# A change to a kernel

A Trainium2 kernel in raw Bass. Each change is traced through the code before it is run; then its result is given, and at the end why.

## The inputs

The reference program's inputs, by name, type and shape:

~~~text
L0_attn_X: float32 [4, 1024, 128]
L0_attn_Wq: float32 [128, 1024]
L0_attn_Wk: float32 [128, 1024]
L0_attn_Wv: float32 [128, 1024]
L0_attn_Wpost: float32 [1024, 128]
L0_ffn_router_w: float32 [8, 128]
L0_ffn_w1: float32 [8, 128, 256]
L0_ffn_w2: float32 [8, 256, 128]
L0_c: float32 [4, 128]
L0_wmod: float32 [128, 768]
L1_attn_Wq: float32 [128, 128]
L1_attn_Wk: float32 [128, 128]
L1_attn_Wv: float32 [128, 128]
L1_attn_Wo: float32 [128, 128]
L1_ffn_gate_w: float32 [8, 128]
L1_ffn_w1: float32 [8, 128, 128]
L1_ffn_b1: float32 [8, 128]
L1_ffn_w2: float32 [8, 128, 128]
L1_ffn_b2: float32 [8, 128]
L1_ffn_w3: float32 [8, 128, 128]
L1_ffn_b3: float32 [8, 128]
L1_ffn_sw1: float32 [256, 128]
L1_ffn_sw2: float32 [256, 128]
L1_ffn_sw3: float32 [128, 256]
L1_c: float32 [4, 128]
L1_wmod: float32 [128, 768]
L2_attn_wq: float32 [128, 32]
L2_attn_bq: float32 [32]
L2_attn_wqc: float32 [32, 0]
L2_attn_bqc: float32 [0]
L2_attn_wqr: float32 [128, 128]
L2_attn_bqr: float32 [128]
L2_attn_wkv: float32 [128, 32]
L2_attn_bkv: float32 [32]
L2_attn_wkr: float32 [128, 128]
L2_attn_bkr: float32 [128]
L2_attn_wkc: float32 [32, 0]
L2_attn_bkc: float32 [0]
L2_attn_wv: float32 [32, 128]
L2_attn_bv: float32 [128]
L2_attn_wo: float32 [128, 128]
L2_attn_bo: float32 [128]
L2_ffn_ln_gamma: float32 [128]
L2_ffn_ln_beta: float32 [128]
L2_ffn_abel_w: float32 [128, 128]
L2_ffn_abel_b: float32 [128]
L2_ffn_moe_gate_w: float32 [128, 8]
L2_ffn_moe_gate_b: float32 [8]
L2_ffn_ew1: float32 [8, 128, 256]
L2_ffn_eb1: float32 [8, 256]
L2_ffn_ew2: float32 [8, 256, 128]
L2_ffn_eb2: float32 [8, 128]
L2_ffn_gens: float32 [3, 128, 128]
L2_ffn_gc_w: float32 [256, 1]
L2_ffn_gc_b: float32 [1]
L2_c: float32 [4, 128]
L2_wmod: float32 [128, 768]
L3_attn_Wq_w: float32 [128, 128]
L3_attn_Wq_b: float32 [128]
L3_attn_Wk_w: float32 [128, 128]
L3_attn_Wk_b: float32 [128]
L3_attn_Wv_w: float32 [128, 128]
L3_attn_Wv_b: float32 [128]
L3_attn_Wo_w: float32 [128, 128]
L3_attn_Wo_b: float32 [128]
L3_attn_Ww_w: float32 [16, 128]
L3_attn_Ww_b: float32 [16]
L3_attn_Wr_w: float32 [16, 128]
L3_attn_Wr_b: float32 [16]
L3_ffn_gate_w: float32 [8, 128]
L3_ffn_gate_b: float32 [8]
L3_ffn_w1: float32 [8, 512, 128]
L3_ffn_b1: float32 [8, 512]
L3_ffn_w2: float32 [8, 128, 512]
L3_ffn_b2: float32 [8, 128]
L3_c: float32 [4, 128]
L3_wmod: float32 [128, 768]
~~~

## The kernel

This version passes the check below. Parts that the changes do not touch are left out, as marked.

~~~python
from contextlib import ExitStack
import concourse.bass as bass
from concourse import mybir
F32 = mybir.dt.float32
F32R = mybir.dt.float32r
BF16 = mybir.dt.bfloat16
I32 = mybir.dt.int32
U32 = mybir.dt.uint32
ALU = mybir.AluOpType
ACT = mybir.ActivationFunctionType
AX = mybir.AxisListType.X
P = 128
BATCH = 4
SEQ = 1024
TILES = SEQ // P
# ... lines 16 to 22 left out
SHIFT_A, SCALE_A, GATE_A, SHIFT_B, SCALE_B, GATE_B = range(6)
# ... lines 24 to 27 left out
def load_and_modulation(nc, t, sem, d):
# ... lines 29 to 33 left out
    with ExitStack() as ctx:
# ... lines 35 to 41 left out
        scales = t.MOD[:, :, SCALE_A:SCALE_B + 1:3, :]
        with nc.Block() as block:
            @block.sync
            def _(sp):
                sp.dma_start(cT[:], d["c_T"]).then_inc(s_c, 16)
                for l in range(LAYERS):
                    sp.dma_start(wmod[:, l, :], d[f"L{l}_wmod"]).then_inc(s_c, 16)
                for b in range(BATCH):
                    sp.dma_start(t.X[:, b * TILES:(b + 1) * TILES, :],
                                 d["L0_attn_X"][b].rearrange("(i p) f -> p i f", p=P)).then_inc(s_once, 16)
                sp.dma_start(t.ident[:], d["ident"]).then_inc(s_once, 16)
                sp.wait_ge(s_once, 16 * (BATCH + 1))
            @block.scalar
            def _(act):
                act.wait_ge(s_c, 16 * (1 + LAYERS))
                act.activation(cs[:], cT[:], ACT.Silu).then_inc(s_silu, 1)
            @block.tensor
            def _(pe):
                pe.wait_ge(s_c, 16 * (1 + LAYERS))
                pe.wait_ge(s_silu, 1)
                for l in range(LAYERS):
                    for j in range(6):
                        mm = pe.matmul(mod_ps[:, (l * 6 + j) * BATCH:(l * 6 + j + 1) * BATCH],
                                       wmod[:, l, j * P:(j + 1) * P], cs[:, l * BATCH:(l + 1) * BATCH],
                                       start=True, stop=True)
                mm.then_inc(s_mm, 1)
            @block.vector
            def _(dve):
                dve.wait_ge(s_mm, 1)
                dve.tensor_copy(t.MOD[:], mod_ps.rearrange("p (l j b) -> p l j b", l=LAYERS, j=6)).then_inc(s_v, 1)
                dve.wait_ge(s_v, 1)
                dve.tensor_scalar(scales, scales, 1.0, None, ALU.add).then_inc(s_v, 1)
                dve.tensor_scalar(sign[:], gates, 0.0, 2.0, ALU.is_ge, ALU.mult).then_inc(s_v, 1)
                dve.scalar_tensor_tensor(size[:], gates, -1.0, gates, ALU.mult, ALU.max).then_inc(s_v, 1)
                dve.wait_ge(s_v, 4)
                dve.tensor_scalar(sign[:], sign[:], -1.0, None, ALU.add).then_inc(s_v, 1)
# ... lines 78 to 84 stand in the diff
    s_add = sem(f"{name}_res_added")
    s_st, s_mv = sem(f"{name}_ln_statistics"), sem(f"{name}_ln_mean_variance")
    s_var, s_v = sem(f"{name}_ln_variance"), sem(f"{name}_ln_vector_steps")
    s_sd = sem(f"{name}_ln_deviation")
    s_xn = sem(f"{name}_ln_normalised")
    s_tr = sem(f"{name}_ln_transposed")
    s_ht = sem(f"{name}_ln_modulated")
    half = TILES // 2
    STEPS = 6
    with ExitStack() as ctx:
        xn = t.YT[:].rearrange("p (i f) -> p i f", f=P)
        st = ctx.enter_context(nc.sbuf_tensor(f"{name}_st", [P, NT, 6], F32))
        mv = ctx.enter_context(nc.sbuf_tensor(f"{name}_mv", [P, NT, 2], F32))
        sc = ctx.enter_context(nc.sbuf_tensor(f"{name}_sc", [P, 5, NT], F32))
        VAR, SD, RS, SQR, TMP = range(5)
        with nc.Block() as block:
            if load is not None:
# ... lines 102 to 107 stand in the diff
                    if add:
                        for c in (2 * b, 2 * b + 1):
                            dve.wait_ge(s_yt, c + 1)
                            x = t.X[:, c * half:(c + 1) * half, :]
                            dve.tensor_tensor(x, t.PS[:, c % 4, :].rearrange("p (i f) -> p i f", f=P), x,
                                              ALU.add).then_inc(s_add, 1)
                        dve.wait_ge(s_add, 2 * b + 2)
                    for i in range(b * TILES, (b + 1) * TILES):
                        dve.bn_stats(st[:, i, :], t.X[:, i, :]).then_inc(s_st, 1)
                def mean_variance(b):
                    dve.wait_ge(s_st, (b + 1) * TILES)
                    for i in range(b * TILES, (b + 1) * TILES):
                        dve.bn_aggr(mv[:, i, :], st[:, i, :]).then_inc(s_mv, 1)
                    dve.wait_ge(s_mv, (b + 1) * TILES)
                    tl = slice(b * TILES, (b + 1) * TILES)
                    dve.tensor_scalar(sc[:, VAR, tl], mv[:, tl, 1], EPS, None, ALU.add).then_inc(s_var, 1)
                def normalise(b):
                    tl = slice(b * TILES, (b + 1) * TILES)
# ... lines 126 to 138 left out
                    for i in range(b * TILES, (b + 1) * TILES):
                        dve.tensor_scalar(xn[:, i, :], t.X[:, i, :], sc[:, SQR, i:i + 1], sc[:, RS, i:i + 1],
# ... lines 141 to 148 left out
            def _(act):
                def modulate(b):
                    for c in (2 * b, 2 * b + 1):
                        act.wait_ge(s_tr, c + 1)
                        act.activation(t.HT[:, c * CH:(c + 1) * CH], t.PS[:, 4 + c % 4, :], ACT.Identity,
                                       bias=t.MOD[:, layer, shift, b:b + 1],
                                       scale=t.MOD[:, layer, scale, b:b + 1]).then_inc(s_ht, 1)
                for b in range(BATCH):
                    act.wait_ge(s_var, b + 1)
                    tl = slice(b * TILES, (b + 1) * TILES)
                    act.activation(sc[:, SD, tl], sc[:, VAR, tl], ACT.Sqrt).then_inc(s_sd, 1)
                    if b > 1:
                        modulate(b - 2)
                modulate(BATCH - 2)
                modulate(BATCH - 1)
            @block.tensor
            def _(pe):
                def turn_back(b):
                    for c in (2 * b, 2 * b + 1):
                        if c >= 4:
                            pe.wait_ge(s_add, c - 3)
                        for i in range(half):
                            mm = pe.transpose(t.PS[:, c % 4, i * P:(i + 1) * P],
                                              t.YT[:, (c * half + i) * P:(c * half + i + 1) * P], t.ident[:])
                        mm.then_inc(s_yt, 1)
                def turn(b):
                    for c in (2 * b, 2 * b + 1):
                        pe.wait_ge(s_xn, (c + 1) * half)
                        if c >= 4:
                            pe.wait_ge(s_ht, c - 3)
                        for i in range(half):
                            mm = pe.transpose(t.PS[:, 4 + c % 4, i * P:(i + 1) * P], xn[:, c * half + i, :], t.ident[:])
# ... lines 181 to 191 left out
def route(nc, t, sem, name, src, router, bias, kind):
# ... lines 193 to 199 left out
    with ExitStack() as ctx:
# ... lines 201 to 210 left out
        with nc.Block() as block:
            @block.tensor
            def _(pe):
                for i in range(NT):
                    mm = pe.matmul(logits_ps[:, i, :], src[:, i * P:(i + 1) * P], router, start=True, stop=True)
                mm.then_inc(s_lg, 1)
                pe.wait_ge(s_parts, 1)
                for b in range(BATCH):
                    for i in range(TILES):
                        mm = pe.transpose(gt_ps[b][0:GATE_ROWS, i * P:(i + 1) * P],
                                          g[:, b * TILES + i].rearrange("p k e -> p (k e)"), t.ident_bf[:])
                    mm.then_inc(s_tr, 1)
            @block.scalar
            def _(act):
                if kind == SOFTMAX_TOP2:
                    act.wait_ge(s_v, 3)
                    act.activation(lg[:], lg[:], ACT.Exp).then_inc(s_e, 1)
                if kind == TOP2_SOFTMAX:
                    act.wait_ge(s_v, 3)
                    act.activation(ratio[:], ratio[:], ACT.Exp).then_inc(s_e, 1)
                for b in range(BATCH):
                    act.wait_ge(s_tr, b + 1)
                    act.activation(t.GT[0:GATE_ROWS, b * SEQ:(b + 1) * SEQ], gt_ps[b][0:GATE_ROWS, 0:SEQ],
                                   ACT.Copy).then_inc(s_gt, 1)
            @block.vector
            def _(dve):
# ... lines 237 to 243 left out
                if bias is None:
# ... lines 245 to 290 left out
def experts(nc, t, sem, name, src, acc, hid, w1_d, w2_d, b1_d, b2_d, act_fn, gate_at):
    parts = hid // (2 * P)
    units = 2 * NCH
    n_w = 2 if b1_d is None else 4
# ... lines 295 to 304 left out
    with ExitStack() as ctx:
# ... lines 306 to 318 left out
        with nc.Block() as block:
            @block.sync
            def _(sp):
                def load(e, k):
                    sp.dma_start(w1[k][:], w1_d[bass.ds(e, 1)].rearrange("a p f -> p (a f)")).then_inc(s_w[k], 16)
                    sp.dma_start(w2[k][:], w2_d[bass.ds(e, 1)].rearrange("a (j p) f -> p (a j) f", p=P)).then_inc(s_w[k], 16)
                    if b1_d is not None:
                        sp.dma_start(b1[k][:], b1_d[bass.ds(e, 1)].rearrange("a p j -> p (a j)")).then_inc(s_w[k], 16)
                        sp.dma_start(b2[k][:], b2_d[bass.ds(e, 1)].rearrange("a p o -> p (a o)")).then_inc(s_w[k], 16)
                for k in range(2):
                    load(k, k)
                with sp.Fori(0, EXPERTS // 2 - 1) as i:
                    for k in range(2):
                        sp.wait_ge(s_y, (2 * i + k + 1) * NCH * parts + 2)
                        sp.sem_inc(s_free, 1)
                        sp.wait_ge(s_t, (2 * i + k + 1) * NCH + 2)
                        load(2 * i + 2 + k, k)
            @block.tensor
            def _(pe):
                def up(i, u, part):
                    k, c, n = u // NCH, u % NCH, u * parts + part
                    if c == 0 and part == 0:
                        pe.wait_ge(s_w[k], 16 * n_w * (i + 1))
                    pe.wait_ge(s_h, i * units * parts + n + 1)
# ... lines 343 to 352 left out
                def down(i, u, part):
                    k, n = u // NCH, u * parts + part
                    pe.wait_ge(s_h, i * units * parts + n + 3)
# ... lines 356 to 362 left out
                with pe.Fori(0, EXPERTS // 2) as i:
                    steps = [(u, part) for u in range(units) for part in range(parts)]
# ... lines 365 to 372 left out
            def _(act):
                act.sem_inc(s_g, 2)
                with act.Fori(0, EXPERTS // 2) as i:
                    for u in range(units):
                        k = u // NCH
                        for part in range(parts):
                            n = u * parts + part
                            act.wait_ge(s_up, i * units * parts + n + 1)
                            if act_fn is None:
                                act.wait_ge(s_h, i * units * parts + n + 1)
                                act.activation(relu[:, n % 2], up_ps[n % 2], ACT.Relu).then_inc(s_relu, 1)
                            else:
                                act.wait_ge(s_y, i * units * parts + n + 1)
# ... lines 386 to 395 left out
            def _(dve):
# ... lines 397 to 399 left out
                def square(i, u, part):
                    n = u * parts + part
                    dve.wait_ge(s_relu, i * units * parts + n + 1)
                    dve.wait_ge(s_y, i * units * parts + n + 1)
                    dve.scalar_tensor_tensor(h[:, n % 2], up_ps[n % 2], 0.0, relu[:, n % 2], ALU.max,
                                             ALU.mult).then_inc(s_h, 1)
                def weigh(i, u):
                    dve.wait_ge(s_y, i * units * parts + (u + 1) * parts + 2)
                    dve.wait_ge(s_g, i * units + u + 3)
                    dve.wait_ge(s_a, i * units + u + 1)
                    if b2_d is None:
# ... lines 411 to 414 left out
                with dve.Fori(0, EXPERTS // 2) as i:
                    for u in range(units):
                        for part in range(parts):
                            if act_fn is None:
# ... lines 419 to 423 left out
            def _(pool):
                pool.memset(acc[:], 0.0).then_inc(s_a, 2)
                with pool.Fori(0, EXPERTS // 2) as i:
                    for u in range(units):
                        c = u % NCH
                        pool.wait_ge(s_t, i * units + u + 3)
                        pool.wait_ge(s_a, i * units + u + 2)
                        part = acc[:, c * CH:(c + 1) * CH]
                        pool.tensor_tensor(part, part, gated[:, u % 2], ALU.add).then_inc(s_a, 1)
def gate_in_place(nc, t, sem, name, layer, gate):
    s = sem(f"{name}_gate_applied")
    with nc.Block() as block:
        @block.vector
        def _(dve):
            for b in range(BATCH):
                y = t.YT[:, b * SEQ:(b + 1) * SEQ]
                dve.tensor_scalar(y, y, t.MOD[:, layer, gate, b:b + 1], None, ALU.mult).then_inc(s, 1)
            dve.wait_ge(s, BATCH)
def open_gates(nc, t, sem, name, d, ctx, router, bias=None, norm=None):
# ... lines 443 to 448 left out
    with nc.sbuf_tensor(f"{name}_sel_f32", [P, 2 * EXPERTS, P], F32) as sel:
        def load(sp):
# ... lines 451 to 453 left out
            if bias is not None:
                sp.dma_start(bias_sb[:], bias.broadcast_to((P, EXPERTS))).then_inc(s, 16)
        if norm is not None:
            norm(load)
        with nc.Block() as block:
            if norm is None:
                @block.sync
                def _(sp):
                    load(sp)
            @block.gpsimd
            def _(pool):
                pool.memset(t.GT[:], 0.0).then_inc(s_c, 1)
                pool.wait_ge(s_c, 1)
            @block.vector
            def _(dve):
                dve.wait_ge(s, 48 if bias is None else 64)
                dve.tensor_copy(t.ident_bf[:], t.ident[:]).then_inc(s_k, 1)
                dve.tensor_copy(t.Sel[:], sel[:]).then_inc(s_k, 1)
                dve.wait_ge(s_k, 2)
    return router_sb[:], None if bias is None else bias_sb[:]
def ffn0(nc, t, sem, d):
    with ExitStack() as ctx:
        router, _ = open_gates(nc, t, sem, "f0", d, ctx, d["L0_router"],
                               norm=lambda load: norm_transpose(nc, t, sem, "f0", 0, SHIFT_B, SCALE_B, load))
# ... lines 478 to 480 left out
def ffn3(nc, t, sem, d, out):
# ... lines 482 to 502 left out
    with ExitStack() as ctx:
# ... lines 504 to 511 left out
        before = table[:, 0:P]
# ... lines 513 to 538 left out
        def load(sp):
# ... lines 540 to 552 left out
        norm_transpose(nc, t, sem, NAME, 3, SHIFT_B, SCALE_B, load)
        with nc.Block() as block:
            @block.sync
            def _(sp):
# ... lines 557 to 569 left out
                half = TILES // 2
                for c in range(NCH):
                    b, r = c // 2, c % 2 * (SEQ // 2)
                    sp.wait_ge(s_ad, c + 1)
                    sp.dma_start(out[b, r:r + SEQ // 2].rearrange("(i p) f -> p i f", p=P),
                                 t.X[:, c * half:(c + 1) * half, :]).then_inc(s_out, 16)
                sp.wait_ge(s_out, 16 * NCH)
            @block.gpsimd
            def _(pool):
                pool.wait_ge(s_rc, NCH)
                pool.wait_ge(s_sl, 1)
                pool.wait_ge(s_z, 16)
                for i in range(NT):
                    pool.indirect_dma_start(xs, bass.IndirectOffsetOnAxis(ap=slot[:, i:i + 1], axis=0),
                                            rows[:, i, :], None).then_inc(s_sc, 16)
                pool.wait_ge(s_rt, NCH)
                for k in range(2):
                    pool.wait_ge(s_ys[k], 16 * ((USED + 1 - k) // 2))
                for i in range(NT):
                    pool.indirect_dma_start(back[:, i, :], None, ys,
                                            bass.IndirectOffsetOnAxis(ap=slot[:, i:i + 1], axis=0)
                                            ).then_inc(s_gt[i // TILES], 16)
# ... lines 592 to 695 left out
            def _(dve):
# ... lines 697 to 772 left out
                half = TILES // 2
                for b in range(BATCH):
                    dve.wait_ge(s_gt[b], 16 * TILES)
                    for c in (2 * b, 2 * b + 1):
                        part = back[:, c * half:(c + 1) * half, :]
                        dve.tensor_tensor(part, part, gate[:, b, :].unsqueeze(1).broadcast_to([P, half, P]),
                                          ALU.mult).then_inc(s_ga, 1)
                    for c in (2 * b, 2 * b + 1):
                        dve.wait_ge(s_ga, c + 1)
                        x = t.X[:, c * half:(c + 1) * half, :]
                        dve.tensor_tensor(x, back[:, c * half:(c + 1) * half, :], x, ALU.add).then_inc(s_ad, 1)
def glu_experts(nc, t, sem, name, src, acc, w_d, b_d):
# ... lines 785 to 795 left out
    with ExitStack() as ctx:
# ... lines 797 to 805 left out
        with nc.Block() as block:
            @block.sync
            def _(sp):
                def load(e, k):
                    sp.dma_start(w[k][:], w_d[bass.ds(e, 1)].rearrange("a p j f -> p (a j) f")).then_inc(s_w[k], 16)
                    sp.dma_start(bias[k][:], b_d[bass.ds(e, 1)].rearrange("a p j -> p (a j)")).then_inc(s_w[k], 16)
                for k in range(2):
                    load(k, k)
                with sp.Fori(0, EXPERTS // 2 - 1) as i:
                    for k in range(2):
                        sp.wait_ge(s_y, (2 * i + k + 1) * NCH + 2)
                        sp.wait_ge(s_t, (2 * i + k + 1) * NCH + 2)
                        load(2 * i + 2 + k, k)
# ... lines 819 to 900 left out
            def _(pool):
                pool.memset(acc[:], 0.0).then_inc(s_a, 2)
                with pool.Fori(0, EXPERTS // 2) as i:
                    for u in range(units):
                        c = u % NCH
                        pool.wait_ge(s_t, i * units + u + 3)
                        pool.wait_ge(s_a, i * units + u + 2)
                        part = acc[:, c * CH:(c + 1) * CH]
                        pool.tensor_tensor(part, part, prod[:, u % 2], ALU.add).then_inc(s_a, 1)
# ... lines 910 to 924 left out
            def _(sp):
                sp.dma_start(w[:], d["L1_shared"]).then_inc(s_w, 16)
# ... lines 927 to 950 left out
            def _(act):
                for c in range(NCH):
                    act.wait_ge(s_u1, c + 1)
                    if c >= 2:
                        act.wait_ge(s_m, c - 1)
                    act.activation(silu[:, c % 2], u1[c % 2], ACT.Silu).then_inc(s_si, 1)
            @block.vector
            def _(dve):
                def add(c):
                    dve.wait_ge(s_y, c + 1)
                    part = acc[:, c * CH:(c + 1) * CH]
                    dve.tensor_tensor(part, y[c % 2], part, ALU.add).then_inc(s_a, 1)
                for c in range(NCH):
                    dve.wait_ge(s_u2, c + 1)
                    dve.wait_ge(s_si, c + 1)
                    if c >= 2:
                        dve.wait_ge(s_y, c - 1)
                    dve.tensor_tensor(m[:, c % 2], u2, silu[:, c % 2], ALU.mult).then_inc(s_m, 1)
                    if c:
                        add(c - 1)
                add(NCH - 1)
def ffn1(nc, t, sem, d):
    with ExitStack() as ctx:
        router, _ = open_gates(nc, t, sem, "f1", d, ctx, d["L1_router"],
                               norm=lambda load: norm_transpose(nc, t, sem, "f1", 1, SHIFT_B, SCALE_B, load))
# ... lines 976 to 1002 left out
            def _(sp):
                sp.dma_start(b1[:], d["L2_gens"]).then_inc(s_in, 16)
                sp.dma_start(table[:], d["expm_table"]).then_inc(s_in, 16)
# ... lines 1006 to 1087 left out
def norm_features(nc, t, sem, xn, d):
# ... lines 1089 to 1091 left out
    with ExitStack() as ctx:
# ... lines 1093 to 1098 left out
        with nc.Block() as block:
            @block.sync
            def _(sp):
                sp.dma_start(affine[:], d["L2_norm"]).then_inc(s_in, 16)
            @block.tensor
            def _(pe):
                def variances(c):
                    pe.wait_ge(s_sq, c + 1)
                    if c >= 2:
                        pe.wait_ge(s_v, 6 * (c - 2) + 1)
                    pe.matmul(var_ps[c % 2], ones[:], sq[:, c % 2], start=True, stop=True).then_inc(s_var, 1)
                pe.wait_ge(s_one, 1)
                for c in range(NCH):
                    if c >= 2:
                        pe.wait_ge(s_c, c - 1)
                    pe.matmul(mean_ps[c % 2], ones[:], t.HT[:, c * CH:(c + 1) * CH],
                              start=True, stop=True).then_inc(s_mean, 1)
                    if c:
                        variances(c - 1)
                variances(NCH - 1)
            @block.scalar
            def _(act):
                def roots(c):
                    act.wait_ge(s_v, 6 * c + 1)
                    act.activation(sd[:, c % 2], var[:, c % 2], ACT.Sqrt).then_inc(s_sd, 1)
                for c in range(NCH):
                    act.wait_ge(s_c, c + 1)
                    if c >= 2:
                        act.wait_ge(s_var, c - 1)
                    act.activation(sq[:, c % 2], xn[:, c * CH:(c + 1) * CH], ACT.Square).then_inc(s_sq, 1)
                    if c:
                        roots(c - 1)
                roots(NCH - 1)
            @block.vector
            def _(dve):
# ... lines 1134 to 1139 left out
                def centre(c):
                    dve.wait_ge(s_mean, c + 1)
                    part = slice(c * CH, (c + 1) * CH)
# ... lines 1143 to 1163 left out
def mix(nc, t, sem, xn, d):
# ... lines 1165 to 1167 left out
    with ExitStack() as ctx:
# ... lines 1169 to 1173 left out
        with nc.Block() as block:
            @block.sync
            def _(sp):
                sp.dma_start(wa[:], d["L2_abel_w"]).then_inc(s_in, 16)
                sp.dma_start(ba[:], d["L2_abel_b"]).then_inc(s_in, 16)
                sp.dma_start(mw[:], d["L2_mix_w"]).then_inc(s_in, 16)
                sp.dma_start(mb[:], d["L2_mix_b"].broadcast_to((P, 1))).then_inc(s_in, 16)
            @block.tensor
            def _(pe):
# ... lines 1183 to 1191 left out
                for c in range(NCH):
                    part = slice(c * CH, (c + 1) * CH)
# ... lines 1194 to 1202 left out
            def _(act):
                def gates(c):
                    act.wait_ge(s_z, c + 1)
                    if c >= 2:
                        act.wait_ge(s_v, 3 * (c - 1))
                    act.activation(g[:, c % 2], t.PS[:, 4 + c % 2, :], ACT.Sigmoid, bias=mb[:, 0:1]).then_inc(s_g, 1)
                act.wait_ge(s_in, 64)
                for c in range(NCH):
                    act.wait_ge(s_p, c + 1)
                    if c >= 2:
                        act.wait_ge(s_v, 3 * (c - 1))
                    act.activation(abel[:, c % 2], t.PS[:, c % 2, :], ACT.Gelu, bias=ba[:, 0:1]).then_inc(s_a, 1)
                    if c:
                        gates(c - 1)
                gates(NCH - 1)
            @block.vector
            def _(dve):
# ... lines 1220 to 1225 left out
                for c in range(NCH):
                    k = c % 2
                    part = slice(c * CH, (c + 1) * CH)
# ... lines 1229 to 1242 left out
def ffn2(nc, t, sem, d):
    with ExitStack() as ctx:
        xn = ctx.enter_context(nc.sbuf_tensor("f2_xn", [P, TOK], F32))
        t.C = ctx.enter_context(nc.sbuf_tensor("expm_C", [P, P], F32))
        norm_transpose(nc, t, sem, "f2", 2, SHIFT_B, SCALE_B)
# ... lines 1248 to 1254 left out
HEADS = 16
HD = P // HEADS
def attention3(nc, t, sem, d):
# ... lines 1258 to 1263 left out
    with ExitStack() as ctx:
# ... lines 1265 to 1275 left out
        def load(sp):
# ... lines 1277 to 1280 left out
        norm_transpose(nc, t, sem, "a3", 3, SHIFT_A, SCALE_A, load)
        with nc.Block() as block:
            @block.tensor
            def _(pe):
# ... lines 1285 to 1290 left out
                for s in range(BATCH):
                    pe.wait_ge(s_o, s + 1)
                    for half in range(2):
                        c = 2 * s + half
                        if c >= 2:
                            pe.wait_ge(s_ot, c - 1)
                        for i in range(4):
                            j = 4 * half + i
                            mm = pe.transpose(t.PS[:, 4 + half, i * P:(i + 1) * P],
                                              o[:, s % 2, j * P:(j + 1) * P], t.ident[:])
                        mm.then_inc(s_tr, 1)
                    for half in range(2):
                        c = 2 * s + half
# ... lines 1304 to 1306 left out
                        pe.matmul(t.PS[:, 6 + half, :], wo[:], ot[:, c * CH:(c + 1) * CH], start=True,
                                  stop=True).then_inc(s_y, 1)
            @block.scalar
            def _(act):
                act.wait_ge(s_v, 1)
                act.activation(nrm[:], n2[:], ACT.Sqrt).then_inc(s_act, 1)
                act.activation(qkv[:, :, W:COLS], qkv[:, :, W:COLS], ACT.Sigmoid).then_inc(s_act, 1)
                for c in range(NCH):
                    act.wait_ge(s_tr, c + 1)
                    act.activation(ot[:, c * CH:(c + 1) * CH], t.PS[:, 4 + c % 2, :], ACT.Copy).then_inc(s_ot, 1)
            @block.vector
            def _(dve):
# ... lines 1319 to 1331 left out
                for half, buf in ((0, prod), (1, sv)):
                    tl = slice(half * NT // 2, (half + 1) * NT // 2)
                    sq = buf[:].rearrange("p a b -> p (a b)").rearrange("p (i f) -> p i f", f=2 * P)
                    dve.tensor_tensor(sq, qkv[:, tl, Q:V], qkv[:, tl, Q:V], ALU.mult).then_inc(s_s, 1)
                for half, buf in ((0, prod), (1, sv)):
                    tl = slice(half * NT // 2, (half + 1) * NT // 2)
                    sq = buf[:].rearrange("p a b -> p (a b)").rearrange("p (i f) -> p i f", f=2 * P)
                    dve.wait_ge(s_s, half + 1)
# ... lines 1340 to 1352 left out
                def finish(s):
# ... lines 1354 to 1358 left out
                    tl = slice(s * TILES, (s + 1) * TILES)
# ... lines 1360 to 1388 left out
            def _(pool):
                FIRST, EACH = 9, 3
                for s in range(BATCH):
                    pool.wait_ge(s_s, s + 3)
                    pool.wait_ge(s_v, FIRST + 2 + EACH * s)
                    pool.tensor_tensor(sv[:].rearrange("p s (h e) -> p (s h) e", e=HD),
                                       qkv[:, :, V:W].rearrange("p i (h e) -> p i h e", e=HD),
                                       bcast(score[:], HD), ALU.mult).then_inc(s_sv, 1)
def causal_attention(nc, t, sem, name, layer, w_d, rows, rope_d, bias_d, down_d, scale):
    J, GROUPS = 4, HEADS // 4
    ITS = BATCH * GROUPS
    STEPS = 12
    LAG, RING, STACKS = 2, 4, 3
    ROWS, K9 = 64, HD + 1
    WIDTH = [512, 384, 256, 128, 512, 512, 512, 512, 512, 384, 256, 128]
    biased = bias_d is not None
    def keys_of(s):
        return (0, s) if s < 4 else (1, s - 4)
    def tile_of(s):
        if s < 4:
            return 3 - s, 0, 0
        return (s, 0, 2) if s < 8 else (15 - s, CH, 3)
    def masked(s):
        return s < 4 or s >= 8
    def halved(s):
        return WIDTH[s] > CH // 2 and s not in (0, 4)
    events = []
    def prologue(b, k):
        if k < 4:
            events.append(("R", b, k // 2, k % 2))
        elif k == 4:
            if biased:
                events.extend([("D", b, 0), ("D", b, 1)])
            events.append(("G", b))
        elif k < 7:
# ... lines 1424 to 1430 stand in the diff
            for p in range(2):
                events.append(("Q", it, s, p))
                if x >= 0 and (p == 0 or halved(x % STEPS)):
                    events.append(("W", x, p))
            if s in (3, STEPS - 1) and it + 1 < ITS:
                events.append(("M", it + 1, int(s > 3)))
            if x >= 0:
                if x % STEPS in (3, STEPS - 1):
                    events.append(("A", 2 * (x // STEPS) + int(x % STEPS == STEPS - 1)))
            if x >= 1 and (x - 1) % STEPS in (3, STEPS - 1):
                events.append(("H", 2 * ((x - 1) // STEPS) + int((x - 1) % STEPS == STEPS - 1)))
            if s == 0 and it >= 0:
# ... lines 1443 to 1454 stand in the diff
                events.append(("O", b - 1, s - 5))
            if it >= 0 and g == 0 and b > 0 and s in (7, 8):
                events.append(("Y", b - 1, s - 7))
    for x in (ITS * STEPS - 2, ITS * STEPS - 1):
        events.extend([("W", x, p) for p in range(2) if p == 0 or halved(x % STEPS)])
    events.append(("A", 2 * ITS - 1))
    events.append(("H", 2 * ITS - 1))
    events += [("O", BATCH - 1, c) for c in range(2)] + [("Y", BATCH - 1, c) for c in range(2)]
    at_s, at_t = {}, {}
    ns = nt = 0
    for e in events:
        if e[0] == "Q":
            if e[1] + 1 < ITS:
                at_s["S", e[1] + 1, e[2], e[3]] = ns
                ns += 1
            if e[1] >= 0:
                for j in (2 * e[3], 2 * e[3] + 1):
                    at_t["T", e[1], e[2], j] = nt
# ... lines 1473 to 1479 left out
    s_in, s_cst, s_ones = sem(f"{name}_loaded"), sem(f"{name}_constants"), sem(f"{name}_ones_set")
# ... lines 1481 to 1488 left out
    s_sp = sem(f"{name}_parts_written")
# ... lines 1490 to 1492 left out
    with ExitStack() as ctx:
        def sb(n, s, dt=F32):
            return ctx.enter_context(nc.sbuf_tensor(f"{name}_{n}", s, dt))
        split = nc.dram_tensor(f"{name}_split", [2, 2, 2 * GROUPS, 2, 2 * HD, SEQ], F32, kind="Internal").ap()
# ... lines 1497 to 1502 left out
        mask = sb("mask", [P, P])
        qs, ks = sb("qs", [P, STACKS, 2, SEQ], F32R), sb("ks", [P, STACKS, 2, SEQ], F32R)
        vst = sb("vst", [P, 2, TILES, HEADS * K9 + ROWS - K9])
        probs = sb("p", [P, RING, J, CH])
        nm, nms = sb("nmax", [P, 2, 5, J, 4]), sb("nmaxs", [P, 2, 2, 2, 2, 2, 4], F32R)
        nmt = sb("nmaxt", [8 * J, 2, P], F32R)
        at, rec = sb("at", [P, CH]), sb("rec", [P, 2, 4, J])
        o, o_t = sb("o", [P, 2, TILES, P]), sb("ot", [P, SEQ])
        pair_ps = [t.PS[:, 2 * k:2 * k + 2, :] for k in range(2)]
        bank_ps = [t.PS[:, 4 + k, :] for k in range(3)]
        at_ps = t.PS[:, 7, :]
        def load(sp):
            sp.dma_start(w[:], w_d).then_inc(s_in, 16)
            sp.dma_start(rope[:], rope_d).then_inc(s_in, 16)
            sp.dma_start(mask[:], rows["causal"]).then_inc(s_in, 16)
            if biased:
                sp.dma_start(bias[:], bias_d[0]).then_inc(s_in, 16)
# ... lines 1520 to 1541 stand in the diff
                            q, k = split[b % 2, :, 2 * g + h]
                            row = ROWS * h
                            for part in range(2):
                                sp.dma_start(qs[row + 2 * part * HD:row + 2 * (part + 1) * HD, it % STACKS].bitcast(F32),
                                             q[part].rearrange("(e p) f -> e (p f)", p=2).unsqueeze(0)
                                             .broadcast_to((2, HD, 2 * SEQ))).then_inc(s_ld[it % STACKS], 16)
                            sp.dma_start(ks[row:row + 4 * HD, it % STACKS].bitcast(F32),
                                         k.rearrange("k (e p) f -> (k e) (p f)", p=2).unsqueeze(0)
                                         .broadcast_to((2, 2 * HD, 2 * SEQ))).then_inc(s_ld[it % STACKS], 16)
                        for h in range(2):
                            row = ROWS * h + 4 * HD
                            sp.dma_start(qs[row:row + 2, it % STACKS].bitcast(F32),
                                         qs[row + 2:row + 4, it % STACKS].bitcast(F32)).then_inc(s_ld[it % STACKS], 16)
                    elif e[0] == "N":
                        _, it, c = e
                        k = 2 * it + c
                        sp.wait_ge(s_tf, at_t[e] + 1)
                        for h in range(2):
                            for p in range(2):
                                row = ROWS * h + 4 * HD
                                sp.dma_start(qs[row:row + 2, it % STACKS, p, c * CH:(c + 1) * CH].bitcast(F32)
                                             .rearrange("a (i f) -> a i f", f=P),
# ... lines 1564 to 1572 stand in the diff
                        k = 4 * b + 2 * c + r
                        pool.wait_ge(s_sf, at_s[e] + 1)
                        if b:
                            pool.wait_ge(s_lo, 4 * b)
                        pool.tensor_tensor(rot[:, r, c * CH:(c + 1) * CH], cosx[:, k % 2], sinx[:, k % 2],
                                           ALU.add).then_inc(s_ro, 1)
                    elif e[0] == "G":
                        b = e[1]
                        for c in range(2):
                            for r in range(2):
                                part = slice(c * CH, (c + 1) * CH)
                                pool.wait_ge(s_hi, 4 * b + 2 * c + r + 1)
                                pool.tensor_tensor(low[:, r, part], rot[:, r, part], high[:, r, part].bitcast(F32),
                                                   ALU.subtract).then_inc(s_lo, 1)
                    elif e[0] == "M":
                        _, it, c = e
                        k = 2 * it + c
                        done = 2 * k
# ... lines 1591 to 1605 left out
            def _(pe):
# ... lines 1607 to 1616 left out
                def quad(it, s, p):
                    new = it + 1
                    if it >= 0:
# ... lines 1620 to 1622 left out
                        for h in range(2):
                            tp = bank(("T", it, s, 2 * p + h))
                            r = ROWS * h
                            pe.matmul(tp[:, 0:WIDTH[s]], ks[r:r + ROWS, it % STACKS, p, kt * P:(kt + 1) * P],
                                      qs[r:r + ROWS, it % STACKS, p, (c + 1) * CH - WIDTH[s]:(c + 1) * CH],
                                      start=True, stop=True).then_inc(s_tq, 1)
                    if new < ITS:
# ... lines 1630 to 1633 left out
                        for h in range(2):
                            r = ROWS * h
                            mm = pe.matmul(ps[:, h, 0:WIDTH[s]], qs[r:r + ROWS, new % STACKS, p, i * P:(i + 1) * P],
                                           ks[r:r + ROWS, new % STACKS, p, k0:k0 + WIDTH[s]], start=True, stop=True)
                        mm.then_inc(s_sq, 1)
                pe.wait_ge(s_in, LOADED)
                pe.wait_ge(s_ones, 2)
                pe.wait_ge(s_cst, 2 if biased else 1)
                weighed = 0
                for e in events:
                    if e[0] == "Q":
                        quad(*e[1:])
                    elif e[0] == "W":
                        it, s = divmod(e[1], STEPS)
                        b, g = divmod(it, GROUPS)
                        c, kt = keys_of(s)
                        half = e[2]
                        if kt == 0 and half == 0:
                            pe.wait_ge(s_at, 2 * it + c)
                            pe.wait_ge(s_tf, at_t["V", b, 1] + 1)
                        if half == 0:
# ... lines 1655 to 1658 left out
                        q0 = CH // 2 * half if halved(s) else 0
                        q1 = CH // 2 if halved(s) and not half else WIDTH[s]
                        for j in range(J):
                            mm = pe.matmul(at_ps[32 * j:32 * j + 32, CH - WIDTH[s] + q0:CH - WIDTH[s] + q1],
                                           vst[:, b % 2, kt, (g * J + j) * K9:(g * J + j) * K9 + 32],
# ... lines 1664 to 1704 left out
                    elif e[0] == "O":
                        _, b, c = e
                        pe.wait_ge(s_sf, at_s["H", 2 * GROUPS * (b + 1) - 1] + 1)
# ... lines 1708 to 1717 left out
            def _(act):
                act.wait_ge(s_in, LOADED)
                act.wait_ge(s_cst, 2 if biased else 1)
# ... lines 1721 to 1723 left out
                for e in events:
                    if e[0] == "Q" and e[1] >= 0:
# ... lines 1726 to 1729 left out
                        for j in (2 * p, 2 * p + 1):
                            act.activation(probs[:, x % RING, j, 0:WIDTH[s]], filled(("T", it, s, j))[:, 0:WIDTH[s]],
                                           ACT.Exp, scale=scale).then_inc(s_tf, 1)
# ... lines 1733 to 1736 left out
                        if k:
                            act.wait_ge(s_sq, at_s["H", k - 1] + 1)
                        act.activation(at[:], at_ps, ACT.Copy).then_inc(s_at, 1)
                    elif e[0] == "N":
                        _, it, c = e
                        k = 2 * it + c
                        ps = filled(e)
                        if k >= 2:
                            act.wait_ge(s_mr[c], 64 * it)
                        act.activation(nmt[:, k % 2, :], ps[0:8 * J, 0:P], ACT.Copy).then_inc(s_tf, 1)
                    elif e[0] == "D":
                        _, b, c = e
                        ps = filled(e)
                        if b:
                            act.wait_ge(s_tq, at_t["V", b - 1, 1] + 1)
                        act.activation(latent[0:32, c * CH:(c + 1) * CH], ps[0:32, :], ACT.Gelu,
                                       bias=bd[:, 0:1]).then_inc(s_tf, 1)
# ... lines 1754 to 1760 stand in the diff
                                part = slice(c * CH, (c + 1) * CH)
                                act.wait_ge(s_ro, k)
                                if biased:
                                    act.activation(rot[:, r, part], rot[:, r, part], ACT.Gelu).then_inc(s_ge, 1)
                                    act.wait_ge(s_ge, k)
                                act.activation(high[:, r, part], rot[:, r, part], ACT.Copy).then_inc(s_hi, 1)
                    elif e[0] == "V":
                        _, b, c = e
                        ps = filled(e)
                        if b >= 2:
                            act.wait_ge(s_pv, (b - 1) * GROUPS * STEPS)
                        for i in range(4 * c, 4 * c + 4):
                            a = act.activation(vst[:, b % 2, i, 0:HEADS * K9].rearrange("p (h e) -> p h e", e=K9)[:, :, 0:HD], ps[:, (i % 4) * P:(i % 4 + 1) * P]
                                               .rearrange("p (h e) -> p h e", e=HD), ACT.Copy)
                        a.then_inc(s_tf, 1)
                    elif e[0] == "O":
                        _, b, c = e
# ... lines 1778 to 1782 left out
            def _(dve):
# ... lines 1784 to 1786 left out
                if biased:
                    dve.memset(latent[32:33, :], 1.0).then_inc(s_cst, 1)
# ... lines 1789 to 1792 left out
                for e in events:
                    if e[0] == "Q" and e[1] + 1 < ITS:
# ... lines 1795 to 1816 left out
                    elif e[0] == "H":
                        k = e[1]
                        it, c = divmod(k, 2)
                        b, g = divmod(it, GROUPS)
# ... lines 1821 to 1829 left out
                    elif e[0] == "R":
                        _, b, c, r = e
                        k = 4 * b + 2 * c + r
                        part = slice(c * CH, (c + 1) * CH)
# ... lines 1834 to 1844 left out
                    elif e[0] == "Y":
                        _, b, c = e
                        ps = filled(e)
                        dve.tensor_scalar(t.YT[:, b * SEQ + c * CH:b * SEQ + (c + 1) * CH], ps[:, 0, :],
                                          bias[:, 5:6] if biased else 0.0, t.MOD[:, layer, GATE_A, b:b + 1],
# ... lines 1850 to 1855 left out
def attention0(nc, t, sem, d):
    WIDE = 64
    PAIRS = HEADS // 2
    NS, NB = 8, 16
    scale = WIDE ** -0.5
# ... lines 1861 to 1873 left out
    s_sp = sem("a0_inverse_sums_copied")
    s_at = sem("a0_heads_normalised")
    s_ge, s_y, s_yt, s_z = sem("a0_gelu"), sem("a0_output"), sem("a0_gated"), sem("a0_input_added")
    with ExitStack() as ctx:
# ... lines 1878 to 1882 left out
        qs, kh, kl = (sb(n, [P, 2, SEQ], F32R) for n in ("qs", "kh", "kl"))
        vst = sb("vst", [P, TILES, P])
# ... lines 1885 to 1899 left out
        first.append(("W", TILES - 1))
        second.append(("W", TILES - 1))
        orders = [first, second]
        def load(sp):
# ... lines 1904 to 1906 left out
        norm_transpose(nc, t, sem, "a0", 0, SHIFT_A, SCALE_A, load)
        with nc.Block() as block:
            @block.sync
            def _(sp):
                with sp.Fori(0, BATCH) as b:
                    with sp.Fori(0, PAIRS) as p:
                        it = b * PAIRS + p
                        sp.wait_ge(s_pj, it * 4 + 4)
                        sp.dma_start(wqk[:].rearrange("p h r f -> p (h r f)"),
                                     d["L0_qk"][bass.ds(p + 1, 1)].rearrange("a p h r f -> p (a h r f)")).then_inc(s_wq, 16)
                        sp.wait_ge(s_vp, it * 2 + 3)
                        sp.dma_start(wv[:], d["L0_v"][bass.ds(p + 1, 1)].rearrange("a p f -> p (a f)")).then_inc(s_wv, 16)
                sp.wait_ge(s_wv, 16 * (BATCH * PAIRS + 1))
            @block.gpsimd
            def _(pool):
                pool.sem_inc(s_rb, 1)
                pool.sem_inc(s_dg, 2)
                pool.memset(ones[:], 1.0).then_inc(s_one, 1)
                with pool.Fori(0, BATCH * PAIRS) as it:
                    for c in range(2):
                        pool.wait_ge(s_rc, it * 2 + c + 2)
                        pool.wait_ge(s_rb, it * 2 + c + 1)
                        pool.tensor_tensor(diag[:], t.ident[:].unsqueeze(1).broadcast_to((P, NS, P)),
                                           bcast(rec[:, c], P), ALU.mult).then_inc(s_dg, 1)
            @block.tensor
            def _(pe):
# ... lines 1933 to 1944 left out
                def score(J, c, n):
# ... lines 1946 to 1949 left out
                    q = qs[:, j, (4 * c + i) * P:(4 * c + i + 1) * P]
                    for part in (kh, kl):
                        for g in range(2):
                            mm = pe.matmul(score_ps[n % 2][:, g * CH:(g + 1) * CH], q, part[:, j, g * CH:(g + 1) * CH],
                                           start=(part is kh), stop=(part is kl))
                    mm.then_inc(s_S, 1)
                def weigh(it, c, kt):
# ... lines 1957 to 1963 left out
                    for j in range(2):
                        pe.matmul(at_ps[WIDE * j:WIDE * (j + 1), :], vst[:, kt, WIDE * j:WIDE * (j + 1)],
# ... lines 1966 to 2023 left out
            def _(act):
                def split_high(J, k):
                    h, r = k // 2, k % 2
                    act.wait_ge(s_pj, J * 4 + k + 1)
                    dst = (qs, kh)[r][:, h, :]
                    act.activation(dst, score_ps[r], ACT.Copy, scale=scale if r == 0 else 1.0).then_inc(s_hi, 1)
# ... lines 2030 to 2041 left out
                with act.Fori(0, BATCH) as b:
                    act.wait_ge(s_vp, b * PAIRS * 2 + 1)
                    act.activation(hb[:], t.HT[:, bass.ds(b * SEQ, SEQ)], ACT.Copy).then_inc(s_hb, 1)
                    with act.Fori(0, PAIRS) as p:
# ... lines 2046 to 2048 left out
                        act.activation(vst[:, 4:8, :].rearrange("p i f -> p (i f)"), blk_ps[1], ACT.Copy).then_inc(s_va, 1)
# ... lines 2050 to 2073 left out
            def _(dve):
                def split_low(J, k):
                    h, r = k // 2, k % 2
                    dve.wait_ge(s_hi, J * 4 + k + 1)
                    if r == 0:
                        rows = qs[WIDE:, h, :]
                        dve.scalar_tensor_tensor(rows, score_ps[0][WIDE:], scale, rows.bitcast(F32), ALU.mult,
# ... lines 2081 to 2093 left out
                def normalise(it, p, c):
                    dve.wait_ge(s_rb, it * 2 + c + 2)
                    dve.wait_ge(s_at, it * 2 + c + 1)
                    dve.tensor_copy(spread[:], rec_ps).then_inc(s_sp, 1)
                    dve.wait_ge(s_sp, it * 2 + c + 1)
# ... lines 2099 to 2110 left out
                with dve.Fori(0, BATCH) as b:
                    with dve.Fori(0, PAIRS) as p:
# ... lines 2113 to 2115 left out
                        dve.tensor_copy(vst[:, 0:4, :].rearrange("p i f -> p (i f)"), blk_ps[0]).then_inc(s_vd, 1)
# ... lines 2117 to 2144 left out
def program(nc, d, out):
    with ExitStack() as ctx:
# ... lines 2147 to 2149 left out
        def sem(name):
            in_use.append(nc.alloc_semaphore(name))
            return in_use[-1]
        def clear_semaphores():
            nc.clear_and_free_semaphores(in_use)
            nc.all_engine_barrier()
            in_use.clear()
        t = Memory()
        t.first = True
        t.X, t.HT, t.YT = sb("X", [P, NT, P]), sb("HT", [P, TOK]), sb("YT", [P, TOK])
# ... lines 2160 to 2168 left out
def layout(inputs):
# ... lines 2170 to 2174 left out
    out = {"L0_attn_X": c(a("L0_attn_X")),
           "c_T": c(np.concatenate([a(f"L{l}_c") for l in range(LAYERS)]).T)}
    for l in range(LAYERS):
        out[f"L{l}_wmod"] = c(a(f"L{l}_wmod"))
# ... lines 2179 to 2270 left out
~~~

## The check

Each version is built for the chip and then run in the instruction-level simulator with its race detector on. The run must end, and the outputs must be finite and agree with the reference within bounds. A version can fail by a data race, a semaphore race, a deadlock, NaN or inf, wrong values, a read of memory that it has not written, or a refusal by the build. The simulator fills memory that was never written with NaN and refuses most reads of bytes that still belong to an earlier tile.

## Change 1, to the kernel above

~~~diff
--- before.py
+++ after.py
@@ -78,7 +78,7 @@
                 dve.wait_ge(s_v, 5)
                 dve.scalar_tensor_tensor(gates, size[:], 0.25, sign[:], ALU.max, ALU.mult).then_inc(s_v, 1)
                 dve.wait_ge(s_v, 6)
-def norm_transpose(nc, t, sem, name, layer, shift, scale, load=None):
+def norm_transpose(nc, t, sem, name, layer, shift, scale, load=None, clear=None):
     add = not t.first
     t.first = False
     s_yt = sem(f"{name}_res_transposed")
@@ -102,6 +102,10 @@
                 @block.sync
                 def _(sp):
                     load(sp)
+            if clear is not None:
+                @block.gpsimd
+                def _(pool):
+                    clear(pool)
             @block.vector
             def _(dve):
                 def statistics(b):
@@ -1424,7 +1428,7 @@
             events.append(("V", b, k - 5))
     for k in range(7):
         prologue(0, k)
-    events += [("X", 0), ("L", 0)]
+    events += [("X", 0, 0), ("L", 0)]
     for it in range(-1, ITS):
         for s in range(STEPS):
             x = it * STEPS + s - LAG
@@ -1443,12 +1447,13 @@
                 events.append(("N", it, 1))
             if s == 4 and it + 1 < ITS:
                 events.append(("N", it + 1, 0))
-            late = it >= 0 and (it + 2) % GROUPS == 0
-            if s == (7 if late else 1) and it + 2 < ITS:
+            if it == 0 and s == 0:
+                events.append(("X", 0, 1))
+            if s == 1 and it + 2 < ITS:
                 events.append(("L", it + 2) if it >= 0 else ("L", 1))
-            if s == 1 and late and it + 2 < ITS:
-                events.append(("X", (it + 2) // GROUPS))
             b, g = divmod(it, GROUPS)
+            if it >= 0 and g == 1 and b + 1 < BATCH and s == 9:
+                events += [("X", b + 1, 0), ("X", b + 1, 1)]
             if it >= 0 and g == 1 and b + 1 < BATCH and 4 <= s < 11:
                 prologue(b + 1, s - 4)
             if it >= 0 and g == 0 and b > 0 and s in (5, 6):
@@ -1520,22 +1525,27 @@
                 sp.dma_start(wd[:], down_d).then_inc(s_in, 16)
                 sp.dma_start(bd[:], bias_d[1]).then_inc(s_in, 16)
         LOADED = 16 * (6 if biased else 3)
-        norm_transpose(nc, t, sem, name, layer, SHIFT_A, SCALE_A, load)
+        def clear(pool):
+            pool.memset(ks[:].bitcast(F32), 1.0).then_inc(s_ones, 1)
+            pool.memset(qs[:].bitcast(F32), 0.0).then_inc(s_ones, 1)
+            pool.memset(vst[:], 1.0).then_inc(s_cst, 1)
+        norm_transpose(nc, t, sem, name, layer, SHIFT_A, SCALE_A, load, clear)
         with nc.Block() as block:
             @block.sync
             def _(sp):
                 sp.wait_ge(s_ones, 2)
                 for e in events:
                     if e[0] == "X":
-                        b = e[1]
+                        _, b, half = e
+                        pairs, parts = slice(half * GROUPS, (half + 1) * GROUPS), slice(half * P // 2, (half + 1) * P // 2)
                         sp.wait_ge(s_lo, 4 * (b + 1))
                         for r in range(2):
                             for k, part in enumerate((high, low)):
-                                sp.dma_start(split[b % 2, r, :, k], part[:, r].bitcast(F32)).then_inc(s_sp, 16)
+                                sp.dma_start(split[b % 2, r, pairs, k], part[parts, r].bitcast(F32)).then_inc(s_sp, 16)
                     elif e[0] == "L":
                         it = e[1]
                         b, g = divmod(it, GROUPS)
-                        sp.wait_ge(s_sp, 64 * (b + 1))
+                        sp.wait_ge(s_sp, 64 if it < 2 else 128 * (b + 1))
                         if it >= STACKS:
                             sp.wait_ge(s_tq, at_t["T", it - STACKS, STEPS - 1, 3] + 1)
                         for h in range(2):
@@ -1564,9 +1574,6 @@
                                              nmt[16 * h + 8 * p:16 * h + 8 * p + 8, k % 2, :].bitcast(F32)).then_inc(s_mr[c], 16)
             @block.gpsimd
             def _(pool):
-                pool.memset(ks[:].bitcast(F32), 1.0).then_inc(s_ones, 1)
-                pool.memset(qs[:].bitcast(F32), 0.0).then_inc(s_ones, 1)
-                pool.memset(vst[:], 1.0).then_inc(s_cst, 1)
                 for e in events:
                     if e[0] == "R":
                         _, b, c, r = e
@@ -1754,7 +1761,7 @@
                     elif e[0] == "G":
                         b = e[1]
                         if b:
-                            act.wait_ge(s_sp, 64 * b)
+                            act.wait_ge(s_sp, 128 * b)
                         for c in range(2):
                             for r in range(2):
                                 k = 4 * b + 2 * c + r + 1
~~~

### Trace

1. Hunks in order.
 - `norm_transpose` gains a parameter `clear=None`.
 - Its block gains a gpsimd body that calls `clear(pool)`.
 - The first X event becomes `("X", 0, 0)`.
 - `("X", 0, 1)` is added at it=0, s=0. L(it+2) always falls at s=1. X(b+1, 0) and X(b+1, 1) fall at g=1, s=9.
 - The three memsets of `ks`, `qs` and `vst` (semaphores `s_ones`, `s_cst`) go into `clear`. X copies half the pairs and half the partitions. L waits on `s_sp` for 64 or 128*(b+1).
 - The memsets leave the attention block's pool body.
 - The scalar G wait becomes `128 * b`.

2. Shapes of the split copy. `split` is [2, 2, 8, 2, 16, 1024], with GROUPS=4 and HD=8. For half=0, pairs are 0:4 and partitions 0*128//2 : 1*128//2 = 0:64. For half=1, pairs are 4:8 and partitions 64:128. The destination is 4*16 rows of 1024 and the source 64 rows of 1024. The old form was 8*16 rows against 128. Pair-major order puts pair q on partitions 16q..16q+15, so pair 4 starts at 64. The bytes land where the old copy put them. Both halves stay within the 128 rows, and dim 0 alone steps partitions, as the Trainium skill's DMA page requires. Each X issues 2*2=4 DMAs, which is 64.

3. Does any L read pairs not yet written? L reads `split[b % 2, :, 2 * g + h]`. L0 takes pairs 0,1 and L1 pairs 2,3, both in half 0. The sync order is X(0,0), L0, then L1 at it=-1, s=1, X(0,1) at it=0, s=0, and L2 at it=0, s=1. L0 and L1 wait for 64, when only four DMAs have been issued, so 64 means that all have landed. L2 takes pairs 4,5 and waits for 128, with exactly eight issued. L3 at it=1, s=1 waits for 128 too. L4 at it=2, s=1 comes after X(1,0) and X(1,1) at it=1, s=9 and waits for 256, with 16 issued. L12 at it=10, s=1 waits for 512, after X(3) at it=9. Every target equals the total issued, so no partial DMA completions can fill a wait. The Trainium skill's DMA page warns about two DMAs in flight on one semaphore; here only the full sum is awaited.

4. Can X(0,1) race with reads of L0 or L1 that are still in flight? It writes pairs 4..7 of `split[0]`; those loads read pairs 0..3. For each r the byte ranges are disjoint, so nothing overlaps.

5. Reuse of `split`. X(1) writes `split[1]` for the first time. X(2) at it=5, s=9 writes `split[0]`, last read by L3. L7 at it=5, s=1 waits on `s_tq` for `at_t["T", 4, 11, 3] + 1`, so the matmuls of iteration 3, which consume L3's stacks, are behind it. X(3) at it=9 follows L11's wait for T(8), which covers L7. The PE wait on `s_ld` is in left-out lines the diff does not alter.

6. Overwriting `high` and `low` for b=1. The R events come at it=1, s=4..7 and G at s=8. The scalar G body waits for `128 * b` = 128, so both halves of batch 0 have been read. Could X(1) increments meet that wait? X(1) first waits `s_lo` >= 8, which pool gives after `s_hi`, which comes after the scalar wait. At b=1 the maximum is therefore 128, and at b=2 it is 256 by the same chain. Pool writes `low` only after `s_hi`, so it inherits the ordering. `rot` is not read by the DMAs.

7. Is there a cycle through the earlier X? At it=1, s=9 sync waits for `s_lo` 8. Pool's G is at s=8 and needs `s_hi`, scalar's G at s=8, which needs `s_sp` 128 (issued at it=0, s=0) and `s_ro` from R at s=4..7. The next sync events are N(2,1) at it=2, s=0 and L4 at s=1, and nothing up to s=8 of it=1 needs them. X(0,1) itself waits for `s_lo` 4, already met by X(0,0). Order inside s=9 is also sound: G was appended at s=8. The chain ends without a cycle.

8. L4 moved from s=7 to s=1. Its stack is 4%3=1, last used by it=1. It waits for T(1, 11, 3), whose quad precedes it=2. N writes for stack 1 were consumed by those T matmuls. Other iterations already load at s=1 with the same distance, and the wait names the reader, so the WAR is covered.

9. The moved memsets. `ks`, `qs` and `vst` are allocated by `sb` before `clear` is defined, and `s_ones`, `s_cst` exist from the declarations before the `ExitStack`. `st`, `mv` and `sc` of `norm_transpose` are allocated while these are live, so they do not share bytes. `load` writes `w`, `rope`, `mask` and bias tensors. The norm bodies touch `t.X`, `t.YT`, `t.HT` and `t.PS`, and read `t.MOD` and `t.ident`, beside their own `st`, `mv` and `sc`. No engine in that block meets the cleared buffers.

10. Are the clears finished before use, since `clear` has no closing wait? Sync still waits `s_ones` 2 before any L. PE waits `s_ones` 2 and `s_cst` at 2 or 1. Scalar waits `s_cst` before V. When biased, `s_cst` gets 1 from the `vst` memset and 1 from the DVE memset of `latent`, so 2 needs both. When unbiased only the pool adds. Counts are unchanged. Printed pool events touch `rot` and `low`, not these three.

11. Do the memsets now run over bytes that the previous stage still uses? They start one block earlier. The same block already lets sync write `w` over that space, and `gate_in_place` ends with `dve.wait_ge(s, BATCH)` before its block closes. `clear_semaphores` holds an all-engine barrier; where it is called is left out. In `experts` the last matmuls are awaited by `s_y` and DVE's `gated` by `s_t`; no wait printed there covers the last pool add, which is left to a barrier. Nothing printed leaves an unordered access.

12. Names and legality. `half`, `pairs` and `parts` are locals of the sync body; the L branch rebinds only `part`. `late` has no printed reader left. Pool memsets into SBUF through `bitcast(F32)` are the former instructions. SBUF size does not grow.

13. Weighing. No step leaves a fault. The riskiest access is L1's read of `split` with only half of batch 0 written; `sp.wait_ge(s_sp, 64 if it < 2 else 128 * (b + 1))` closes it, because pairs 2,3 lie in half 0. The residual doubt is the earlier memset over the previous stage's bytes. The forecast is a pass.

Verdict before the run: it passes the check (chance of passing: 88 in 100).

### Result

The version passed the check. It also gave the right result on a Trainium2 chip.

## Why change 1 passed

A near version failed with a semaphore race:

~~~text
SemaphoreRace: SP (I-3353) waits for semaphore $118 a1_parts_written >= 192, which can be met by SP (I-3338) (incremented it to 144), SP (I-3339) (incremented it to 160), SP (I-3340) (incremented it to 176), SP (I-3341) (incremented it to 192) and also by SP (I-3343) (incremented it to 208), SP (I-3344) (incremented it to 224), SP (I-3345) (incremented it to 240), SP (I-3346) (incremented it to 256): on hardware the wait may pass after either.
~~~

From that version to this one:

~~~diff
--- before.py
+++ after.py
@@ -1546,5 +1546,5 @@
                         it = e[1]
                         b, g = divmod(it, GROUPS)
-                        sp.wait_ge(s_sp, 128 * b + 64 * (1 if g < 2 else 2))
+                        sp.wait_ge(s_sp, 64 if it < 2 else 128 * (b + 1))
                         if it >= STACKS:
                             sp.wait_ge(s_tq, at_t["T", it - STACKS, STEPS - 1, 3] + 1)
~~~

The place most easily broken is the L wait after a split copy cut into two groups of four DMAs on one semaphore. `sp.wait_ge(s_sp, 64 if it < 2 else 128 * (b + 1))` keeps it right, because each target equals everything issued so far. Only `("X", 0, 0)` precedes L0 and L1, giving 4 * 16 = 64. Both halves precede L2 and L3, giving 128. X(1,0) and X(1,1) both precede L4, giving 256.

The near version waited for `128 * b + 64 * (1 if g < 2 else 2)`. For batch 0 this gives the same targets. For L4, with b=1 and g=0, it gives 128 + 64 = 192, although both halves were already issued at s=9. The message shows this: I-3338 to I-3341 raise the count from 128 to 192, and I-3343 to I-3346 raise it from 192 to 256. The second four can therefore fill the count while a first-half DMA is still unfinished.

The deciding rule is in the message: a wait must not be one that increments it did not count can help meet, unless they are ordered after the wait or after the increments it counted. The Trainium skill's DMA page states the mechanism: DMAs in flight on one semaphore can satisfy a partial sum before the earlier one has landed. The near version's behaviour on a chip is not run.

The trace in hindsight. The forecast was right. Step 3 decided it: it compared targets with the total issued (64, 128, 256, 512) and named partial completions as the danger. Steps 2 and 4 placed the halves on disjoint pairs.

Step 12 is false in "the L branch rebinds only `part`": that branch also assigns `it`, `b`, `g`, `h`, `q`, `k` and `row`. X sets its own `b`, `half`, `pairs` and `parts` before using them.

Step 7's position for N(2,1) follows from the printed `if s == 0 and it >= 0:`. Step 5 relies on a left-out `s_ld` wait, and step 11 on left-out earlier-stage lines. For the doubt about the early memsets, the simulator pass reports no race in the version as run; the chip run shows only a right result.

To carry over. When one copy is split into groups of DMAs that share a semaphore, compare every wait's target with the total issued before it on each trip. A target for the first group alone is safe only if the second group cannot yet have been issued, or if its increments are ordered after those of the first group.
